# A change to a kernel

A Trainium2 kernel in raw Bass. Each change is traced through the code before it is run; then its result is given, and at the end why.

## The inputs

From the reference program:

~~~python
kernel_name = 'mk_xattn_ffn_d2_seqx_r4_cdb3c2'
~~~

The reference program's inputs, by name, type and shape:

~~~text
x: float32 [32, 128, 1024]
ctx_4096: float32 [32, 128, 1024]
L0_ffn_W_base: float32 [1024, 1024]
L0_ffn_b_base: float32 [1024]
L0_ffn_W_router: float32 [8, 1024]
L0_ffn_A_stack: float32 [8, 16, 1024]
L0_ffn_B_stack: float32 [8, 1024, 16]
L1_xattn_Wq: float32 [128, 128]
L1_xattn_bq: float32 [128]
L1_xattn_Wk: float32 [128, 128]
L1_xattn_bk: float32 [128]
L1_xattn_Wv: float32 [128, 128]
L1_xattn_bv: float32 [128]
L1_xattn_Wo: float32 [128, 128]
L1_xattn_bo: float32 [128]
L1_ffn_A: float32 [4, 16, 1024]
L1_ffn_B: float32 [4, 1024, 16]
L1_ffn_Wr: float32 [4, 1024]
~~~

## The kernel

This version passes the check below. Parts that the changes do not touch are left out, as marked.

~~~python
import math
from contextlib import ExitStack
import numpy as np
import concourse.bass as bass
from concourse import mybir
F32 = mybir.dt.float32
F16 = mybir.dt.float16
BF16 = mybir.dt.bfloat16
ALU = mybir.AluOpType
ACT = mybir.ActivationFunctionType
AX_X = mybir.AxisListType.X
P = 128
# ... lines 13 to 17 left out
W_SCALE = 256.0
class Signal:
    def __init__(self, sem, per):
        self.sem = sem
        self.per = per
    def after(self, b, k=None):
        return b * self.per + (self.per if k is None else k)
def spectral_tables():
    n = P
    half = n // 2
# ... lines 28 to 33 left out
    scale = np.full((half, 1), 2.0 / n)
    scale[0] = 1.0 / n
# ... lines 36 to 46 left out
    tables = [fwd, corr_1, corr_2, weights_re, weights_im, agg_re, agg_im]
# ... lines 48 to 50 left out
(CTX_FWD, CTX_RE, CTX_IM, CTX_K, CTX_V) = range(5)
def first(b):
    return isinstance(b, int) and b == 0
def early(b):
    return isinstance(b, int) and b < 2
def words(t):
    v = t.bitcast(F16)
# ... lines 58 to 64 stand in the diff
# ... lines 65 to 68 left out
    HEADS, WINDOW = 8, 16
    HD = P // HEADS
    QB = 16
    NBLK = D // QB
    KEYS = 2 * QB
    PAD = WINDOW // 2
    NG = 4
    GB = NBLK // NG
# ... lines 77 to 81 left out
    with ctx:
        def sb(name, shape, dt=F32):
            return ctx.enter_context(nc.sbuf_tensor(name, shape, dt))
# ... lines 85 to 92 left out
        def signal(name, per=1):
            return Signal(ctx.enter_context(nc.semaphore(name)), per)
        tab = sb("tab", [P, 7, P])
        w_ctx_h = sb("w_ctx_h", [P, 5, P], F16)
        w_ctx_l = sb("w_ctx_l", [P, 5, P], F16)
        ident = sb("ident", [P, P])
# ... lines 99 to 105 stand in the diff
        w_ra0_h = sb("w_ra0_h", [P, KT, E0 + P], F16)
# ... lines 107 to 110 left out
        bias_att = sb("bias_att", [P, 4])
# ... lines 112 to 116 left out
        ctx_f = x_res
        ctx_hl = sb("ctx_hl", [P, 2, 2, D], F16)
# ... lines 119 to 133 left out
        x_b = sb("x_b", [P, D])
        xn_b = sb("xn_b", [P, D])
# ... lines 136 to 141 left out
        q_diag = sb("q_diag", [P, NBLK, P])
        v_diag = sb("v_diag", [P, 2, NBLK // 2, 2, P // 2])
        x_c = sb("x_c", [P, 2, D])
# ... lines 145 to 147 left out
        rows_c = sb("rows_c", [P, D])
# ... lines 149 to 151 left out
        q_hl = sc[:, :, :, :].rearrange("p a n k -> p (a n k)")
        v_t = [even_words[:, :], p_hl[:, :, :, :].rearrange("p a n k -> p (a n k)")]
        xt_c = sc_t[:, :, :, :].rearrange("p a n k -> p (a n k)")
        xn_c = v_t[1]
# ... lines 156 to 172 left out
        ln_lead = [little(1) for n in range(4)]
# ... lines 174 to 178 left out
        one = little(1)
# ... lines 180 to 187 left out
        pb_all, pc_all = flat(pb[:, :, :]), flat(pc[:, :, :])
# ... lines 189 to 193 left out
        tab_in = signal("tab_in")
        const_in = signal("const_in")
        w_in = signal("w_in")
        const_set = signal("const_set")
        power_set = signal("power_set")
        ctxw_in = signal("ctxw_in")
# ... lines 200 to 206 stand in the diff
        xres_in = signal("xres_in", 16)
        ctx_read = signal("ctx_read", 16)
        ctxh_out = signal("ctxh_out")
# ... lines 210 to 216 left out
        ln_rs = [signal(f"ln_rs{n}") for n in range(4)]
# ... lines 218 to 220 left out
        mm_ctx = signal("mm_ctx")
        mm_q = signal("mm_q")
        v_out = signal("v_out", 3)
        mm_vagg = signal("mm_vagg", 2)
# ... lines 225 to 241 left out
        prod_w = signal("prod_w", 4)
        sum_w = signal("sum_w", 2)
# ... lines 244 to 263 left out
        bias_added = signal("bias_added")
        x2_out = signal("x2_out")
        x4_out = signal("x4_out", 2)
        mm_k = signal("mm_k")
        mm_v = signal("mm_v")
# ... lines 269 to 274 left out
# ... lines 275 to 283 stand in the diff
# ... lines 284 to 292 left out
# ... lines 293 to 299 stand in the diff
        CONSTS_SET = 9
        SPLITS = 4
        WEIGHTS_SPLIT = SPLITS + 3
# ... lines 303 to 313 left out
        def during(i):
            return lambda lag: 0 <= i - lag < BATCH
# ... lines 316 to 367 left out
            def step(i, live):
                if live(1):
                    load_x_res(i - 1)
                if live(2):
                    place_values(i - 2, 0)
                if live(-1) and not first(i):
                    load_x(i + 1)
                if live(2):
                    place_values(i - 2, 1)
                if live(-1):
                    load_ctx(i + 1)
                if live(3):
                    store(i - 3)
# ... lines 381 to 384 left out
        def _(pe):
# ... lines 386 to 391 left out
            def project_ctx(n, slot, table):
                high, low = ctx_hl[:, slot, 0, :], ctx_hl[:, slot, 1, :]
                for h in range(2):
                    cols = slice(h * HALF, (h + 1) * HALF)
                    mm(pa[:, n + h, :], w_ctx_h[:, table, :], high[:, cols], start=True, stop=False)
# ... lines 397 to 410 stand in the diff
                project(pa, 2, xn_a, tab[:, FWD, :]).then_inc(mm_q.sem, 1)
            def a_corr(b, h):
# ... lines 413 to 415 left out
                for j in range(4 * h, 4 * h + 4):
                    place = pa[:, h, (j % 4) * P:(j % 4 + 1) * P]
# ... lines 418 to 430 stand in the diff
# ... lines 431 to 433 left out
                for j in range(KT):
                    place = pa[:, 2 + j // 4, (j % 4) * P:(j % 4 + 1) * P]
# ... lines 436 to 453 left out
            def rows_to_features(b, n, ln, source, place):
# ... lines 455 to 460 left out
                for j in range(KT):
                    last = nc.tensor.transpose(place[:, j // 4, (j % 4) * P:(j % 4 + 1) * P],
                                               source[:, j * P:(j + 1) * P], ident[:, :])
                    if j % 4 == 3:
                        last.then_inc(tr_x[n].sem, 1)
# ... lines 466 to 471 stand in the diff
                    cols = slice(j * P, (j + 1) * P)
                    for rows, weights in ((xt_h, w_ra0_h), (xt_h, w_ra0_l), (xt_l, w_ra0_h)):
# ... lines 474 to 477 left out
            def b_base(b, h, part):
                if h == 0 and part == 0:
                    pe.wait_ge(midt_out[0].sem, midt_out[0].after(b))
                for j in range(part * KT // 2, (part + 1) * KT // 2):
                    cols = slice(j * P, (j + 1) * P)
                    for m, (rows, weights) in enumerate(((xt_h, w_base_h), (xt_h, w_base_l), (xt_l, w_base_h))):
                        mm(pb[:, h, :], rows[:, cols], weights[:, j, h * HALF:(h + 1) * HALF],
                           start=(j == 0 and m == 0), stop=False)
# ... lines 486 to 492 left out
            def b_mid(b):
                pe.wait_ge(midl_out[0].sem, midl_out[0].after(b))
# ... lines 495 to 516 stand in the diff
# ... lines 517 to 521 left out
                for i in range(GB):
                    blk = g * GB + i
                    place = pc[:, 0, i * KEYS:(i + 1) * KEYS]
# ... lines 525 to 560 left out
            def c_delta(b):
                pe.wait_ge(midt_out[1].sem, midt_out[1].after(b))
                for h in range(2):
                    cols = slice(h * HALF, (h + 1) * HALF)
# ... lines 565 to 577 stand in the diff
                if live(2):
                    b_base(i - 2, 1, 1)
                    b_mid(i - 2)
# ... lines 581 to 587 stand in the diff
                if live(2):
                    b_base(i - 2, 0, 1)
# ... lines 590 to 608 left out
                if live(3):
# ... lines 610 to 616 stand in the diff
                    a_query(i)
                if live(1):
                    rows_to_features(i - 1, 0, 1, xn_b, pb)
                if live(2):
# ... lines 621 to 639 stand in the diff
                return nc.scalar.activation(dst, src, ACT.Copy)
            def a_norm_rows(b):
                act.wait_ge(ln_shift.sem, ln_shift.after(b))
                if not first(b):
                    act.wait_ge(mm_wre.sem, mm_wre.after(b - 1))
# ... lines 645 to 656 stand in the diff
                    act.wait_ge(sum_w.sem, sum_w.after(b - 1, 1))
                for half in range(2):
                    rows = slice(half * P // 2, (half + 1) * P // 2)
                    other = slice((1 - half) * P // 2, (2 - half) * P // 2)
                    copy(v_im[rows, :], pa_lo[other, :]).then_inc(v_out.sem, 1)
                if not first(b):
                    act.wait_ge(sum_w.sem, sum_w.after(b - 1))
                copy(v_re[:, :], pa_lo).then_inc(v_out.sem, 1)
            def a_values_long(b, n):
# ... lines 666 to 678 stand in the diff
                for j in range(4 * h, 4 * h + 4):
                    nc.scalar.activation(prob[:, j, :], pa[:, h, (j % 4) * P:(j % 4 + 1) * P], ACT.Exp,
                                         bias=neg_max[:, j:j + 1]).then_inc(exp_out.sem, 1)
            def a_transposed(b, h):
                act.wait_ge(tr_w.sem, tr_w.after(b, h + 1))
                copy(wt[:, h * HALF:(h + 1) * HALF], pa[:, 2 + h, :]).then_inc(wt_out.sem, 1)
            def b_features(b, h):
                if h == 0 and not first(b):
                    act.wait_ge(v_placed.sem, v_placed.after(b - 1))
# ... lines 688 to 693 stand in the diff
                nc.scalar.activation(k_h[:, PAD:PAD + D], pa_hi, ACT.Identity, bias=bias_att[:, 1:2])\
                    .then_inc(kh_out.sem, 1)
            v_halves = words(v_pad[:, :])
            def b_values(b):
                act.wait_ge(mm_v.sem, mm_v.after(b))
                if not first(b):
                    act.wait_ge(vt_out.sem, vt_out.after(b - 1))
                nc.scalar.activation(v_halves[:, PAD:PAD + D, HI], pa_hi, ACT.Identity,
                                     bias=bias_att[:, 2:3]).then_inc(vh_out.sem, 1)
            def b_queries(b):
                act.wait_ge(mm_qq.sem, mm_qq.after(b))
                if not first(b):
# ... lines 706 to 723 stand in the diff
                                     bias=lg_neg[n][:, :]).then_inc(gt_exp[n].sem, 1)
            def experts_mid(b, n):
                act.wait_ge(tr_mid[n].sem, tr_mid[n].after(b))
                if n == 0:
                    copy(mid0_t[:, :, :].rearrange("p a t -> p (a t)"), mid0_place).then_inc(midt_out[0].sem, 1)
                else:
                    copy(mid1_t[:, :], mid1_place).then_inc(midt_out[1].sem, 1)
# ... lines 731 to 751 left out
            def split_weights():
# ... lines 753 to 758 left out
                nc.scalar.activation(w_ra0_h[:, :, :].rearrange("p k n -> p (k n)"), ra0_f32, ACT.Copy,
# ... lines 760 to 768 stand in the diff
# ... lines 769 to 793 left out
                if live(3):
# ... lines 795 to 801 stand in the diff
                    c_attended(i - 3, 2)
                    c_attended(i - 3, 3)
                if live(1):
# ... lines 805 to 813 stand in the diff
# ... lines 814 to 817 left out
# ... lines 818 to 848 stand in the diff
            def layer_norm(b, n, rows):
                for h in range(2):
                    v.bn_stats(bn[n][:, h, :], rows[:, h * HALF:(h + 1) * HALF]).then_inc(ln_bn[n].sem, 1)
# ... lines 852 to 859 left out
            def normalise(b, n, rows, place):
                if n in (2, 3):
                    dve.wait_ge(ln_mean[n].sem, ln_mean[n].after(b))
                dve.wait_ge(ln_rs[n].sem, ln_rs[n].after(b))
                v.tensor_scalar(place[:, :], rows, mv[n][:, 0:1], rs_y[n][:, :],
                                ALU.subtract, ALU.mult).then_inc(ln_out[n].sem, 1)
# ... lines 866 to 919 left out
            def a_residual(b):
# ... lines 921 to 924 left out
                v.tensor_tensor(x_b[:, :], pa_lo, x_res[:, :], ALU.add).then_inc(x1_out.sem, 1)
# ... lines 926 to 949 stand in the diff
            def low_half(place, source, column, high, signal):
# ... lines 951 to 956 stand in the diff
                dve.wait_ge(vh_out.sem, vh_out.after(b))
                low_half(v_halves[:, PAD:PAD + D, LO], pa_hi, 2, v_halves[:, PAD:PAD + D, HI], vl_out)
            def b_values(b, odd):
                if odd == 0:
                    dve.wait_ge(vl_out.sem, vl_out.after(b))
                    dve.wait_ge(mm_ffn[0].sem, mm_ffn[0].after(b))
                elif not first(b):
                    dve.wait_ge(tr_x[1].sem, tr_x[1].after(b - 1))
                v.transpose(v_t[odd], v_pad[:, odd * QB:odd * QB + D]).then_inc(vt_out.sem, 1)
# ... lines 966 to 1018 left out
            def c_sums(b, g):
                blocks = slice(g * GB, (g + 1) * GB)
                dve.wait_ge(sc_exp.sem, sc_exp.after(b, g + 1))
                v.tensor_reduce(sc_sum[:, blocks], sc[:, g % 2, :, :], AX_X, ALU.add).then_inc(sum_out.sem, 1)
                dve.wait_ge(sum_out.sem, sum_out.after(b, g + 1))
                v.reciprocal(sc_rec[:, blocks], sc_sum[:, blocks]).then_inc(srec_out.sem, 1)
            def c_transpose(b, g):
                dve.wait_ge(pl_out.sem, pl_out.after(b, g + 1))
                if g >= 2:
# ... lines 1028 to 1037 stand in the diff
                normalise(b, 3, rows_c[:, :], xn_c)
            def c_result(b, h):
                dve.wait_ge(mm_ffn[1].sem, mm_ffn[1].after(b))
                cols = slice(h * HALF, (h + 1) * HALF)
                v.scalar_tensor_tensor(out=rows_c[:, cols], in0=pc[:, h, :], scalar=1.0 / W_SCALE,
                                       in1=rows_c[:, cols], op0=ALU.mult, op1=ALU.add).then_inc(x4_out.sem, 1)
            def split_weights(parts):
# ... lines 1045 to 1047 left out
                for part in parts:
                    quarter = min(part, SPLITS - 1)
                    cols = slice(quarter * KT * D // SPLITS, (quarter + 1) * KT * D // SPLITS)
                    place, high, whole = [
# ... lines 1052 to 1055 left out
                        (w_b1_l0[low, :], w_b1_hh[low, :], b1_f32[low, :])][max(0, part - SPLITS + 1)]
# ... lines 1057 to 1063 stand in the diff
                    gates(i - 1, 0, pb, E0)
# ... lines 1065 to 1086 left out
                    b_values_low(i - 1)
# ... lines 1088 to 1104 stand in the diff
                if live(2):
# ... lines 1106 to 1120 left out
                    variance(i, 1)
# ... lines 1122 to 1128 stand in the diff
                    a_product(i + 1)
# ... lines 1130 to 1152 left out
            v.memset(lg[0][:, :], GONE).then_inc(const_set.sem, 1)
            v.memset(lg[1][:, :], GONE).then_inc(const_set.sem, 1)
            v.memset(k_h[:, :], 0.0).then_inc(const_set.sem, 1)
            v.memset(k_l[:, :], 0.0).then_inc(const_set.sem, 1)
            v.memset(v_pad[:, :], 0.0).then_inc(const_set.sem, 1)
            v.memset(w_b1_l0[E1 * RANK:P, :], 0.0).then_inc(const_set.sem, 1)
            dve.wait_ge(ctxw_hi.sem, 1)
# ... lines 1160 to 1168 stand in the diff
            def root(b, n):
                pool.wait_ge(ln_mv[n].sem, ln_mv[n].after(b))
                g_.tensor_tensor(rs_v[n][:, :], mv[n][:, 1:2], rs_eps[:, :], ALU.add).then_inc(ln_eps[n].sem, 1)
# ... lines 1172 to 1176 left out
                if n == 0:
                    pool.wait_ge(ln_less.sem, ln_less.after(b))
                    pool.wait_ge(ln_rs[0].sem, ln_rs[0].after(b))
                    g_.tensor_tensor(rs_shift[:, :], rs_less[:, :], rs_y[0][:, :], ALU.mult)\
                        .then_inc(ln_shift.sem, 1)
            def b_bias(b):
                if first(b):
# ... lines 1184 to 1192 stand in the diff
                g_.tensor_tensor([agg_re, agg_im][n], [agg_re, agg_im][n], [v_im, v_re][n][:, :],
                                 [ALU.add, ALU.subtract][n]).then_inc(sum_w.sem, 1)
# ... lines 1195 to 1199 left out
            def a_normalise(b):
                pool.wait_ge(rec_out.sem, rec_out.after(b))
# ... lines 1202 to 1222 stand in the diff
                g_.tensor_tensor(sc[:, g % 2, :, :], sc[:, g % 2, :, :],
                                 sc_rec[:, blocks].unsqueeze(2).to_broadcast([P, GB, KEYS]), ALU.mult)\
                    .then_inc(p_out.sem, 1)
# ... lines 1226 to 1249 stand in the diff
                    c_normalise(i - 1, 1)
                    c_low(i - 1, 1)
                    c_normalise(i - 1, 2)
                    c_low(i - 1, 2)
                    c_normalise(i - 1, 3)
                    c_low(i - 1, 3)
# ... lines 1256 to 1262 stand in the diff
                if live(1):
                    root(i - 1, 3)
# ... lines 1265 to 1286 stand in the diff
    from concourse.bass_utils import run_bass_kernel_spmd as run
    f = {k: np.asarray(v) for k, v in inputs.items()}
    def tiles(w):
        return w.T.reshape(8, 128, -1).transpose(1, 0, 2)
# ... lines 1291 to 1297 stand in the diff
        "spectra": spectral_tables()[0],
# ... lines 1299 to 1305 stand in the diff
        "b0": f["L0_ffn_B_stack"].transpose(0, 2, 1).reshape(128, 1024),
        "wqo": np.stack([f["L1_xattn_Wq"].T, f["L1_xattn_Wo"].T[channels]], 1),
# ... lines 1308 to 1322 left out
~~~

## The check

Each version is built for the chip and then run in the instruction-level simulator with its race detector on. The run must end, and the outputs must be finite and agree with the reference within bounds. A version can fail by a data race, a semaphore race, a deadlock, NaN or inf, wrong values, a read of memory that it has not written, or a refusal by the build. The simulator fills memory that was never written with NaN and refuses most reads of bytes that still belong to an earlier tile.

## Change 1, to the kernel above

~~~diff
--- before.py
+++ after.py
@@ -58,7 +58,7 @@
     names = " ".join("abc"[:len(v.shape) - 1])
     return v.rearrange(f"{names} (n two) -> {names} n two", two=2)
 LO, HI = 0, 1
-def build(nc, x, ctx_in, spectra, ctx_w, identity, band, parity, base_w, base_b, ra0, b0, wqo, biases,
+def build(nc, x, ctx_in, spectra, ctx_w, identity, band, one_head, base_w, base_b, ra0, b0, wqo, biases,
           ra1, b1, out):
     BATCH, _, D = x.shape
     KT = D // P
@@ -99,7 +99,7 @@
         ident_bf = sb("ident_bf", [P, P], BF16)
         band_mask = sb("band_mask", [P, KEYS])
         band_bf = sb("band_bf", [P, KEYS], BF16)
-        par = sb("par", [P, 2])
+        own = sb("own", [P, HEADS])
         w_base_h = sb("w_base_h", [P, KT, D], F16)
         w_base_l = sb("w_base_l", [P, KT, D], F16)
         bias_base = sb("bias_base", [P, D])
@@ -200,7 +200,6 @@
         ctxw_hi = signal("ctxw_hi")
         ctxw_lo = signal("ctxw_lo")
         vdiag_set = signal("vdiag_set")
-        qdiag_set = signal("qdiag_set")
         w_hi = signal("w_hi")
         w_lo = signal("w_lo")
         x_in = signal("x_in", 16)
@@ -275,9 +274,8 @@
         ql_out = signal("ql_out")
         vt_out = signal("vt_out", 2)
         PAIRS = HEADS // 2
-        POOL_PAIR = PAIRS - 1
         v_placed = signal("v_placed", 16 * 2 * PAIRS)
-        qd_out = signal("qd_out", 4 * (PAIRS - 1))
+        qd_out = signal("qd_out", 2 * (HEADS - 2))
         qd_pool = signal("qd_pool", 4)
         mm_sc = signal("mm_sc", NG)
         max_out = signal("max_out", NG)
@@ -293,7 +291,7 @@
         av_out = signal("av_out", 2 * NG)
         mm_o = signal("mm_o")
         x3_out = signal("x3_out")
-        tables = [(tab, spectra), (ident, identity), (band_mask, band), (par, parity)]
+        tables = [(tab, spectra), (ident, identity), (band_mask, band), (own, one_head)]
         consts = [(w_att, wqo), (bias_att, biases), (w_ra1, ra1)]
         TABLES_IN = 16 * len(tables)
         CONSTS_IN = 16 * (len(consts) + 1)
@@ -397,14 +395,16 @@
                     mm(pa[:, n + h, :], w_ctx_h[:, table, :], low[:, cols], start=False, stop=False)
                     last = mm(pa[:, n + h, :], w_ctx_l[:, table, :], high[:, cols], start=False, stop=True)
                 return last
-            def a_context(b, slot):
+            def a_context(b):
                 if first(b):
                     pe.wait_ge(ctxw_lo.sem, 1)
                 pe.wait_ge(ctxl_out.sem, ctxl_out.after(b))
                 if not first(b):
                     pe.wait_ge(x1_out.sem, x1_out.after(b - 1))
-                project_ctx(0, slot, CTX_FWD).then_inc(mm_ctx.sem, 1)
+                project_ctx(0, b % 2, CTX_FWD).then_inc(mm_ctx.sem, 1)
             def a_query(b):
+                if first(b):
+                    pe.wait_ge(tab_in.sem, TABLES_IN)
                 if not first(b):
                     pe.wait_ge(prod_w.sem, prod_w.after(b - 1))
                 pe.wait_ge(ln_out[0].sem, ln_out[0].after(b))
@@ -418,13 +418,13 @@
                     mm(place, c1[:, j * P:(j + 1) * P], tab[:, CORR_1, :], start=True, stop=False)
                     last = mm(place, c2[:, j * P:(j + 1) * P], tab[:, CORR_2, :], start=False, stop=True)
                 last.then_inc(mm_corr.sem, 1)
-            def a_context_long(b, n, slot):
+            def a_context_long(b, n):
                 if n == 0:
                     pe.wait_ge(prod_q.sem, prod_q.after(b))
                     pe.wait_ge(prod_q2.sem, prod_q2.after(b))
                 else:
                     pe.wait_ge(vagg_out.sem, vagg_out.after(b, n))
-                project_ctx(2, slot, [CTX_RE, CTX_IM][n]).then_inc(mm_vagg.sem, 1)
+                project_ctx(2, b % 2, [CTX_RE, CTX_IM][n]).then_inc(mm_vagg.sem, 1)
             def a_transpose(b):
                 pe.wait_ge(prob_out.sem, prob_out.after(b))
                 if first(b):
@@ -466,6 +466,7 @@
             def b_router(b):
                 if first(b):
                     pe.wait_ge(w_lo.sem, WEIGHTS_SPLIT)
+                    pe.wait_ge(const_set.sem, CONSTS_SET)
                 pe.wait_ge(xtl_out.sem, xtl_out.after(b))
                 n = 0
                 for j in range(KT):
@@ -495,22 +496,24 @@
                 nc.tensor.transpose(mid0_place[:, 0:P], mid_hl[0][:, 0, :], ident_h[:, :])
                 nc.tensor.transpose(mid0_place[:, P:2 * P], mid_hl[0][:, 1, :], ident_h[:, :])\
                     .then_inc(tr_mid[0].sem, 1)
-            def b_keys(b, slot):
+            def b_keys(b):
                 if last_a(b):
                     pe.wait_ge(prod_w.sem, prod_w.after(b))
                 else:
                     pe.wait_ge(vagg_out.sem, vagg_out.after(b + 1))
-                project_ctx(2, slot, CTX_K).then_inc(mm_k.sem, 1)
-            def b_values(b, slot):
+                project_ctx(2, b % 2, CTX_K).then_inc(mm_k.sem, 1)
+            def b_values(b):
                 pe.wait_ge(kl_out.sem, kl_out.after(b))
-                project_ctx(2, slot, CTX_V).then_inc(mm_v.sem, 1)
+                project_ctx(2, b % 2, CTX_V).then_inc(mm_v.sem, 1)
             def b_queries(b):
+                if first(b):
+                    pe.wait_ge(const_in.sem, CONSTS_IN)
                 pe.wait_ge(ln_out[2].sem, ln_out[2].after(b))
                 project(pb, 0, xn_b, w_att[:, 0, :]).then_inc(mm_qq.sem, 1)
             q_halves = words(q_diag[:, :, :])
             def c_scores(b, g):
                 if g % 2 == 0:
-                    pe.wait_ge(qd_out.sem, qd_out.after(b, (g // 2 + 1) * 2 * (PAIRS - 1)))
+                    pe.wait_ge(qd_out.sem, qd_out.after(b, (g // 2 + 1) * (HEADS - 2)))
                     pe.wait_ge(qd_pool.sem, qd_pool.after(b, (g // 2 + 1) * 2))
                 if g == 0:
                     if not first(b):
@@ -565,13 +568,13 @@
                     mm(pc[:, h, :], mid1_t[:, :], w_b1_hh[:, cols], start=True, stop=False)
                     last = mm(pc[:, h, :], mid1_t[:, :], w_b1_l0[:, cols], start=False, stop=True)
                 last.then_inc(mm_ffn[1].sem, 1)
-            def step(i, odd, live):
+            def step(i, live):
                 if live(2):
                     b_router(i - 2)
                 if live(3):
                     c_attend(i - 3, 0)
                 if live(2):
-                    b_keys(i - 2, odd)
+                    b_keys(i - 2)
                     b_base(i - 2, 1, 0)
                 if live(3):
                     c_scores(i - 3, 3)
@@ -581,7 +584,7 @@
                 if live(3):
                     c_attend(i - 3, 1)
                 if live(2):
-                    b_values(i - 2, odd)
+                    b_values(i - 2)
                     b_base(i - 2, 0, 0)
                 if live(3):
                     c_attend(i - 3, 2)
@@ -610,7 +613,7 @@
                     c_mid(i - 3)
                     c_delta(i - 3)
                 if live(0):
-                    a_context(i, odd)
+                    a_context(i)
                 if live(2):
                     c_scores(i - 2, 0)
                 if live(0):
@@ -621,19 +624,14 @@
                     c_scores(i - 2, 1)
                 if live(0):
                     a_corr(i, 0)
-                    a_context_long(i, 0, odd)
+                    a_context_long(i, 0)
                     a_corr(i, 1)
                 if live(2):
                     c_scores(i - 2, 2)
                 if live(0):
-                    a_context_long(i, 1, odd)
+                    a_context_long(i, 1)
             for i in range(-2, BATCH + 4):
-                if i == 0:
-                    pe.wait_ge(tab_in.sem, TABLES_IN)
-                if i == 1:
-                    pe.wait_ge(const_in.sem, CONSTS_IN)
-                    pe.wait_ge(const_set.sem, CONSTS_SET)
-                step(i, i % 2, during(i))
+                step(i, during(i))
         @block.scalar
         def _(act):
             def copy(dst, src):
@@ -645,12 +643,12 @@
                     act.wait_ge(mm_wim.sem, mm_wim.after(b - 1))
                 nc.scalar.activation(xn_a[:, :], x_a[:, :], ACT.Identity, bias=rs_shift[:, :],
                                      scale=rs_y[0][:, :]).then_inc(ln_out[0].sem, 1)
-            def ctx_high(b, slot):
+            def ctx_high(b):
                 act.wait_ge(ctx_read.sem, ctx_read.after(b))
                 if not early(b):
                     act.wait_ge(mm_k.sem, mm_k.after(b - 2))
                     act.wait_ge(mm_v.sem, mm_v.after(b - 2))
-                copy(ctx_hl[:, slot, 0, :], ctx_f[:, :]).then_inc(ctxh_out.sem, 1)
+                copy(ctx_hl[:, b % 2, 0, :], ctx_f[:, :]).then_inc(ctxh_out.sem, 1)
             def a_values(b):
                 act.wait_ge(mm_ctx.sem, mm_ctx.after(b))
                 if not first(b):
@@ -666,13 +664,13 @@
                 act.wait_ge(mm_vagg.sem, mm_vagg.after(b, n + 1))
                 act.wait_ge([prod_q, prod_q2][n].sem, [prod_q, prod_q2][n].after(b))
                 copy([v_re, v_im][n][:, :], pa_hi).then_inc(vagg_out.sem, 1)
-            def spread(b, n, rows, place, slot):
+            def spread(b, n, rows, place):
                 act.wait_ge(ln_part[n].sem, ln_part[n].after(b))
                 if n == 2:
                     act.wait_ge(tr_x[0].sem, tr_x[0].after(b))
                 else:
                     act.wait_ge(pt_out.sem, pt_out.after(b))
-                nc.scalar.activation(place[:, :], rows[:, slot, :] if n == 2 else rows[:, :], ACT.Square, bias=ln_lead[n][:, :], scale=-D ** -0.5,
+                nc.scalar.activation(place[:, :], rows[:, b % 2, :] if n == 2 else rows[:, :], ACT.Square, bias=ln_lead[n][:, :], scale=-D ** -0.5,
                                      accum_out=mv[n][:, 1:2]).then_inc(ln_mv[n].sem, 1)
             def a_exp(b, h):
                 act.wait_ge(negmax_out.sem, negmax_out.after(b))
@@ -688,6 +686,9 @@
                 act.wait_ge(tr_x[0].sem, tr_x[0].after(b, h + 1))
                 copy(xt_h[:, h * HALF:(h + 1) * HALF], pb[:, h, :]).then_inc(xt_out[0].sem, 1)
             def b_keys(b):
+                if first(b):
+                    act.wait_ge(const_set.sem, CONSTS_SET)
+                    act.wait_ge(const_in.sem, CONSTS_IN)
                 act.wait_ge(mm_k.sem, mm_k.after(b))
                 if not first(b):
                     act.wait_ge(mm_sc.sem, mm_sc.after(b - 1))
@@ -706,18 +707,18 @@
                     act.wait_ge(pl_out.sem, pl_out.after(b - 1))
                 nc.scalar.activation(words(q_hl)[:, :, HI], pb_all, ACT.Identity, bias=bias_att[:, 0:1])\
                     .then_inc(qh_out.sem, 1)
-            def b_query_blocks(b, pair, a, half):
-                if pair == 0 and a == 0:
+            def b_query_blocks(b, head, half):
+                if head == 0:
                     act.wait_ge(ql_out.sem, ql_out.after(b))
-                    act.wait_ge(qdiag_set.sem, 1)
-                    if not first(b):
+                    if first(b):
+                        act.wait_ge(w_lo.sem, WEIGHTS_SPLIT)
+                        act.wait_ge(tab_in.sem, TABLES_IN)
+                    else:
                         act.wait_ge(mm_sc.sem, mm_sc.after(b - 1, 2 * half + 2))
-                rows = slice(32 * pair, 32 * pair + 32)
                 blocks = slice(half * NBLK // 2, (half + 1) * NBLK // 2)
-                source = q_hl[rows, :].rearrange("p (n t) -> p n t", t=QB)[:, blocks]
-                col = (2 * pair + a) * QB
-                nc.scalar.activation(q_diag[rows, blocks, col:col + QB], source, ACT.Copy,
-                                     scale=par[rows, a:a + 1]).then_inc(qd_out.sem, 1)
+                nc.scalar.activation(q_diag[:, blocks, head * QB:(head + 1) * QB],
+                                     q_hl.rearrange("p (n t) -> p n t", t=QB)[:, blocks], ACT.Copy,
+                                     scale=own[:, head:head + 1]).then_inc(qd_out.sem, 1)
             def experts_exp(b, n, source, experts):
                 act.wait_ge(top2_neg[n].sem, top2_neg[n].after(b))
                 nc.scalar.activation(source[:, 0, EXP_AT:EXP_AT + experts], lg[n][:, 0:experts], ACT.Exp,
@@ -760,9 +761,9 @@
                                      scale=W_SCALE).then_inc(w_hi.sem, 1)
                 for part, whole in ((w_b0_h, b0_f32), (w_b1_hh, b1_f32)):
                     nc.scalar.activation(part[:, :], whole, ACT.Copy, scale=W_SCALE).then_inc(w_hi.sem, 1)
-            def step(i, odd, live):
-                if live(3):
-                    b_query_blocks(i - 3, 1, 1, 1)
+            def step(i, live):
+                if live(3):
+                    b_query_blocks(i - 3, 3, 1)
                     c_exp(i - 3, 0)
                 if live(2):
                     b_features(i - 2, 0)
@@ -795,7 +796,7 @@
                     c_attended(i - 3, 1)
                     c_high(i - 3, 3)
                 if live(0):
-                    ctx_high(i, odd)
+                    ctx_high(i)
                 if live(2):
                     b_values(i - 2)
                 if live(3):
@@ -805,9 +806,9 @@
                     a_transposed(i - 1, 0)
                     a_transposed(i - 1, 1)
                 if live(2):
-                    spread(i - 2, 2, x_c, xn_b, odd)
-                if live(3):
-                    spread(i - 3, 3, rows_c, xn_c, 1 - odd)
+                    spread(i - 2, 2, x_c, xn_b)
+                if live(3):
+                    spread(i - 3, 3, rows_c, xn_c)
                 if live(0):
                     a_norm_rows(i)
                 if live(3):
@@ -818,31 +819,27 @@
                 if live(3):
                     experts_exp(i - 3, 1, pc, E1)
                 if live(2):
-                    b_query_blocks(i - 2, 0, 0, 0)
-                    b_query_blocks(i - 2, 2, 1, 0)
-                    b_query_blocks(i - 2, 0, 1, 0)
+                    b_query_blocks(i - 2, 0, 0)
+                    b_query_blocks(i - 2, 5, 0)
+                    b_query_blocks(i - 2, 1, 0)
                 if live(3):
                     experts_mid(i - 3, 1)
                 if live(2):
-                    b_query_blocks(i - 2, 1, 1, 0)
-                    b_query_blocks(i - 2, 2, 0, 0)
-                    b_query_blocks(i - 2, 1, 0, 0)
-                    b_query_blocks(i - 2, 0, 0, 1)
-                    b_query_blocks(i - 2, 0, 1, 1)
-                    b_query_blocks(i - 2, 1, 0, 1)
+                    b_query_blocks(i - 2, 3, 0)
+                    b_query_blocks(i - 2, 4, 0)
+                    b_query_blocks(i - 2, 2, 0)
+                    b_query_blocks(i - 2, 0, 1)
+                    b_query_blocks(i - 2, 1, 1)
+                    b_query_blocks(i - 2, 2, 1)
                 if live(0):
                     a_values(i)
                 if live(2):
-                    b_query_blocks(i - 2, 2, 0, 1)
-                    b_query_blocks(i - 2, 2, 1, 1)
+                    b_query_blocks(i - 2, 4, 1)
+                    b_query_blocks(i - 2, 5, 1)
             act.wait_ge(ctxw_in.sem, 16)
             copy(w_ctx_h[:, :, :].rearrange("p n c -> p (n c)"), ctx_w_f32).then_inc(ctxw_hi.sem, 1)
             for i in range(-2, BATCH + 4):
-                if i == 1:
-                    act.wait_ge(tab_in.sem, TABLES_IN)
-                    act.wait_ge(const_set.sem, CONSTS_SET)
-                    act.wait_ge(const_in.sem, CONSTS_IN)
-                step(i, i % 2, during(i))
+                step(i, during(i))
         @block.vector
         def _(dve):
             v = nc.vector
@@ -926,24 +923,24 @@
             def b_norm(b, n, before):
                 dve.wait_ge(before.sem, before.after(b))
                 layer_norm(b, n, x_b)
-            def b_norm_rows(b, n, slot):
+            def b_norm_rows(b, n):
                 if n == 1:
                     if not first(b):
                         dve.wait_ge(mm_qq.sem, mm_qq.after(b - 1))
                 else:
                     dve.wait_ge(tr_x[0].sem, tr_x[0].after(b))
-                normalise(b, n, x_b[:, :] if n == 1 else x_c[:, slot, :], xn_b)
+                normalise(b, n, x_b[:, :] if n == 1 else x_c[:, b % 2, :], xn_b)
             def b_features(b, h):
                 cols = slice(h * HALF, (h + 1) * HALF)
                 dve.wait_ge(xt_out[0].sem, xt_out[0].after(b, h + 1))
                 v.tensor_tensor(xt_l[:, cols], pb[:, h, :], xt_h[:, cols], ALU.subtract)\
                     .then_inc(xtl_out.sem, 1)
-            def b_base(b, slot):
+            def b_base(b):
                 dve.wait_ge(mm_ffn[0].sem, mm_ffn[0].after(b))
                 dve.wait_ge(bias_added.sem, bias_added.after(b))
                 if not early(b):
                     dve.wait_ge(x3_out.sem, x3_out.after(b - 2))
-                v.scalar_tensor_tensor(out=x_c[:, slot, :], in0=pb_all, scalar=1.0 / W_SCALE, in1=x_b[:, :],
+                v.scalar_tensor_tensor(out=x_c[:, b % 2, :], in0=pb_all, scalar=1.0 / W_SCALE, in1=x_b[:, :],
                                        op0=ALU.mult, op1=ALU.add, accum_out=ln_sum[2][:, :])\
                     .then_inc(x2_out.sem, 1)
             v_halves = words(v_pad[:, :])
@@ -951,6 +948,8 @@
                 v.scalar_tensor_tensor(out=place, in0=source, scalar=bias_att[:, column:column + 1], in1=high,
                                        op0=ALU.add, op1=ALU.subtract).then_inc(signal.sem, 1)
             def b_keys(b):
+                if first(b):
+                    dve.wait_ge(const_in.sem, CONSTS_IN)
                 dve.wait_ge(kh_out.sem, kh_out.after(b))
                 low_half(k_l[:, PAD:PAD + D], pa_hi, 1, k_h[:, PAD:PAD + D], kl_out)
             def b_values_low(b):
@@ -1028,10 +1027,10 @@
                     dve.wait_ge(mm_av.sem, mm_av.after(b, g - 1))
                 v.transpose(sc_t[:, g % 2, :, :].rearrange("p n k -> p (n k)"),
                             p_hl[:, g % 2, :, :].rearrange("p n k -> p (n k)")).then_inc(pt_out.sem, 1)
-            def c_attention_residual(b, slot):
+            def c_attention_residual(b):
                 dve.wait_ge(mm_o.sem, mm_o.after(b))
                 dve.wait_ge(x2_out.sem, x2_out.after(b))
-                v.scalar_tensor_tensor(out=rows_c[:, :], in0=pc_all, scalar=bias_att[:, 3:4], in1=x_c[:, slot, :],
+                v.scalar_tensor_tensor(out=rows_c[:, :], in0=pc_all, scalar=bias_att[:, 3:4], in1=x_c[:, b % 2, :],
                                        op0=ALU.add, op1=ALU.add, accum_out=ln_sum[3][:, :])\
                     .then_inc(x3_out.sem, 1)
             def c_norm_rows(b):
@@ -1057,7 +1056,7 @@
                     dve.wait_ge(w_hi.sem, part + 1)
                     v.scalar_tensor_tensor(out=place, in0=whole, scalar=W_SCALE, in1=high, op0=ALU.mult,
                                            op1=ALU.subtract).then_inc(w_lo.sem, 1)
-            def step(i, odd, live):
+            def step(i, live):
                 if live(2):
                     c_subtract(i - 2, 2)
                 if live(1):
@@ -1088,17 +1087,17 @@
                 if live(-1):
                     a_norm(i + 1)
                 if live(1):
-                    b_base(i - 1, 1 - odd)
+                    b_base(i - 1)
                 if live(-1):
                     variance(i + 1, 0)
                 if live(1):
                     mean(i - 1, 2, x2_out)
                     b_values(i - 1, 0)
                 if live(2):
-                    c_attention_residual(i - 2, odd)
+                    c_attention_residual(i - 2)
                     mean(i - 2, 3, x3_out)
                 if live(1):
-                    b_norm_rows(i - 1, 2, 1 - odd)
+                    b_norm_rows(i - 1, 2)
                 if live(0):
                     a_products(i, 0)
                     a_products(i, 1)
@@ -1122,7 +1121,7 @@
                 if live(1):
                     c_scores(i - 1, 0)
                 if live(0):
-                    b_norm_rows(i, 1, odd)
+                    b_norm_rows(i, 1)
                 if live(1):
                     c_subtract(i - 1, 0)
                 if live(-1):
@@ -1160,9 +1159,7 @@
             v.tensor_tensor(w_ctx_l[:, :, :].rearrange("p n c -> p (n c)"), ctx_w_f32,
                             w_ctx_h[:, :, :].rearrange("p n c -> p (n c)"), ALU.subtract).then_inc(ctxw_lo.sem, 1)
             for i in range(-2, BATCH + 4):
-                if i == 1:
-                    dve.wait_ge(const_in.sem, CONSTS_IN)
-                step(i, i % 2, during(i))
+                step(i, during(i))
         @block.gpsimd
         def _(pool):
             g_ = nc.gpsimd
@@ -1184,9 +1181,9 @@
                     pool.wait_ge(const_in.sem, CONSTS_IN)
                 pool.wait_ge(ln_out[1].sem, ln_out[1].after(b))
                 g_.tensor_tensor(x_b[:, :], x_b[:, :], bias_base[:, :], ALU.add).then_inc(bias_added.sem, 1)
-            def ctx_low(b, slot):
+            def ctx_low(b):
                 pool.wait_ge(ctxh_out.sem, ctxh_out.after(b))
-                g_.tensor_tensor(ctx_hl[:, slot, 1, :], ctx_f[:, :], ctx_hl[:, slot, 0, :], ALU.subtract)\
+                g_.tensor_tensor(ctx_hl[:, b % 2, 1, :], ctx_f[:, :], ctx_hl[:, b % 2, 0, :], ALU.subtract)\
                     .then_inc(ctxl_out.sem, 1)
             def a_sum(b, n):
                 pool.wait_ge(prod_w.sem, prod_w.after(b, n + 3))
@@ -1202,21 +1199,19 @@
                 g_.tensor_tensor(prob[:, :, :], prob[:, :, :],
                                  rec_w[:, :].unsqueeze(2).to_broadcast([P, KT, P]), ALU.mult)\
                     .then_inc(prob_out.sem, 1)
-            pool_rows = slice(32 * POOL_PAIR, 32 * POOL_PAIR + 32)
-            def b_query_blocks(b, a, half):
-                if first(b) and a == 0 and half == 0:
-                    pool.wait_ge(qdiag_set.sem, 1)
-                if a == 0:
+            def b_query_blocks(b, head, half):
+                if head == HEADS - 2:
                     pool.wait_ge(ql_out.sem, ql_out.after(b))
-                    if not first(b):
+                    if first(b):
+                        pool.wait_ge(w_lo.sem, WEIGHTS_SPLIT)
+                        pool.wait_ge(tab_in.sem, TABLES_IN)
+                    else:
                         pool.wait_ge(mm_sc.sem, mm_sc.after(b - 1, 2 * half + 2))
-                col = (2 * POOL_PAIR + a) * QB
                 blocks = slice(half * NBLK // 2, (half + 1) * NBLK // 2)
-                g_.tensor_tensor(q_diag[pool_rows, blocks, col:col + QB],
-                                 q_hl[pool_rows, :].rearrange("p (n t) -> p n t", t=QB)[:, blocks],
-                                 par[pool_rows, a:a + 1].unsqueeze(2).to_broadcast([32, NBLK // 2, QB]),
+                g_.tensor_tensor(q_diag[:, blocks, head * QB:(head + 1) * QB],
+                                 q_hl.rearrange("p (n t) -> p n t", t=QB)[:, blocks],
+                                 own[:, head:head + 1].unsqueeze(2).to_broadcast([P, NBLK // 2, QB]),
                                  ALU.mult).then_inc(qd_pool.sem, 1)
-                pool.wait_ge(qd_pool.sem, qd_pool.after(b, 2 * half + a + 1))
             def c_normalise(b, g):
                 blocks = slice(g * GB, (g + 1) * GB)
                 pool.wait_ge(srec_out.sem, srec_out.after(b, g + 1))
@@ -1226,24 +1221,15 @@
             def clear_values():
                 pool.wait_ge(w_lo.sem, WEIGHTS_SPLIT)
                 g_.memset(v_diag[:, :, :, :, :], 0.0).then_inc(vdiag_set.sem, 1)
-            def clear_queries():
-                pool.wait_ge(w_lo.sem, WEIGHTS_SPLIT)
-                g_.memset(q_diag[:, :, :], 0.0).then_inc(qdiag_set.sem, 1)
-            def step(i, odd, live):
-                if live(1):
-                    b_query_blocks(i - 1, 1, 1)
+            def step(i, live):
+                if live(1):
+                    b_query_blocks(i - 1, 7, 1)
                 if live(0):
                     root(i, 1)
                 if first(i - 0):
                     clear_values()
                 if live(0):
                     b_bias(i)
-                if first(i - 0):
-                    clear_queries()
-                if live(0):
-                    pool.wait_ge(bias_added.sem, bias_added.after(i))
-                if live(0):
-                    pool.wait_ge(ln_rs[1].sem, ln_rs[1].after(i))
                 if live(1):
                     c_normalise(i - 1, 0)
                     c_low(i - 1, 0)
@@ -1256,7 +1242,7 @@
                 if live(-1):
                     a_normalise(i + 1)
                 if live(-2):
-                    ctx_low(i + 2, odd)
+                    ctx_low(i + 2)
                     root(i + 2, 0)
                 if live(0):
                     root(i, 2)
@@ -1265,22 +1251,13 @@
                 if live(-1):
                     a_sum(i + 1, 0)
                     a_sum(i + 1, 1)
-                if live(-1):
-                    pool.wait_ge(sum_w.sem, sum_w.after(i + 1, 2))
-                if live(-1):
-                    pool.wait_ge(sum_w.sem, sum_w.after(i + 1, 1))
-                if live(1):
-                    pool.wait_ge(ln_rs[3].sem, ln_rs[3].after(i - 1))
-                if live(0):
-                    b_query_blocks(i, 0, 0)
-                    b_query_blocks(i, 1, 0)
-                    b_query_blocks(i, 0, 1)
+                if live(0):
+                    b_query_blocks(i, 6, 0)
+                    b_query_blocks(i, 7, 0)
+                    b_query_blocks(i, 6, 1)
             pool.wait_ge(power_set.sem, 3)
             for i in range(-2, BATCH + 4):
-                if i == 0:
-                    pool.wait_ge(tab_in.sem, TABLES_IN)
-                    pool.wait_ge(const_set.sem, CONSTS_SET)
-                step(i, i % 2, during(i))
+                step(i, during(i))
 _OUTS = [((32, 128, 1024), "float32")]
 def kernel(**inputs):
     import concourse.bacc as bacc
@@ -1291,7 +1268,6 @@
     head_order = [2 * pair + a for a in range(2) for pair in range(4)]
     channels = np.concatenate([np.arange(16 * h, 16 * h + 16) for h in head_order])
     key = np.arange(32)[None, :] - (np.arange(128) % 16)[:, None]
-    odd_head = (np.arange(128) // 16) % 2
     data = {
         "x": f["x"],
         "ctx_in": f["ctx_4096"],
@@ -1299,7 +1275,7 @@
         "ctx_w": np.concatenate([spectral_tables()[1], np.stack([f["L1_xattn_Wk"].T, f["L1_xattn_Wv"].T], 1)], 1),
         "identity": np.eye(128, dtype=np.float32),
         "band": np.where((key >= 0) & (key < 16), 0.0, GONE).astype(np.float32),
-        "parity": np.stack([1 - odd_head, odd_head], 1).astype(np.float32),
+        "one_head": (np.arange(128)[:, None] // 16 == np.arange(8)).astype(np.float32),
         "base_w": tiles(f["L0_ffn_W_base"]),
         "base_b": f["L0_ffn_b_base"],
         "ra0": tiles(np.concatenate([f["L0_ffn_W_router"], f["L0_ffn_A_stack"].reshape(128, 1024)])),
~~~

### Trace

1. The diff in order.
- `parity` becomes `one_head`; `par` [P, 2] becomes `own` [P, 8], loaded on `tab_in`.
- `qdiag_set` and `POOL_PAIR` go; `qd_out` is `2 * (HEADS - 2)` per batch.
- PE: `slot` becomes `b % 2`; the `tab_in`, `const_set` and `const_in` waits move into `a_query`, `b_router` and `b_queries`; `c_scores` gets a new count expression.
- ACT: `b % 2`; waits move into `b_keys`; `b_query_blocks` writes `q_diag[:, blocks, head*16:(head+1)*16]` on 128 partitions.
- DVE: `b % 2`; the `const_in` wait moves into `b_keys`.
- Pool: `b % 2`; `b_query_blocks` covers heads 6 and 7 on 128 partitions and loses its trailing `qd_pool` wait. `clear_queries` goes, as do waits on `bias_added`, `ln_rs[1]`, `sum_w` (two), `ln_rs[3]`, `tab_in` and `const_set`.
- Host: `one_head[p, h] = (p // 16 == h)`.

2. Slots. Calls with batch i, i-2 or i+2 passed `odd = i % 2`, equal to `b % 2`. DVE `b_base(i - 1, 1 - odd)`: at i = 1, b = 0 and slot 0; at i = 2, b = 1 and slot 1. `spread(i - 3, 3, ...)` ignores its slot for n = 3, and `b_norm_rows(i, 1)` reads `x_b`. Every slot index is unchanged.

3. Counts. `qd_out` per batch was 4·3 = 12 and is 2·6 = 12. ACT issues heads 0, 5, 1, 3, 4, 2 of half 0 (6), then 0, 1, 2, 4, 5 of half 1 and head 3 in the next step (6). `c_scores` waits for 12b+6 at g = 0 and 12b+12 at g = 2: 6 and 12 for b = 0, 378 and 384 for b = 31. Pool issues (6,0), (7,0), (6,1), then (7,1) in the next step: 4 per batch, and PE waits for 4b+2 and 4b+4. `TABLES_IN` stays 64.

4. Values and coverage of `q_diag`. Before, rows 32·pair..+32 of column block 2·pair+a held q times `par`, and the memset left the rest zero. Now column block `head` holds q on partitions 16·head..+16 and q·0 elsewhere, the same matrix for finite q. Does dropping the memset leave unwritten bytes? Eight heads × 16 columns = 128 columns, two halves × 32 blocks = 64 blocks, 128 partitions: every element is written before the matching `c_scores` wait passes. `q_hl` holds f16 pairs read as f32; the high half sets the exponent, so q·0 is a finite zero and both halves read as zero.

5. Operand legality. ACT takes `own[:, head:head + 1]` as a [128, 1] f32 scale from SBUF. Pool's three operands are SBUF f32 of shape [128, 32, 16], all starting at partition 0. `own` grows by 24 bytes per partition.

6. First access by the query-block writers. Both writers wait on `w_lo` ≥ 7 and `tab_in` ≥ 64 at batch 0 in their first call (head 0 on ACT, head 6 on Pool), and later calls issue behind those waits. That covers the DMA of `own` and the staging that `clear_queries` waited out. Whether anything else aliases `q_diag` is in left-out lines. Reads of `q_hl` follow `ql_out.after(b)`; overwrites follow `mm_sc.after(b - 1, 2 * half + 2)`. ACT and Pool write disjoint columns.

7. Moved PE waits. In step 0 the printed order is `a_context(0)`, which uses `w_ctx_h/l` behind `ctxw_lo`, then `a_query(0)`, the first printed user of `tab`, which now waits on `tab_in`. `ident` users follow it. `b_router(0)` opens step 2 with `const_set` ≥ 9, ahead of `c_delta`, the reader of the memset `w_b1_l0`. `w_att` is read in `b_queries` behind `const_in`. `CONSTS_IN` counts one DMA beyond `consts`; Pool's `b_bias` waits on it for `bias_base`, so the count of 64 fits. ACT's `b_keys(0)` waits on `const_set` before writing `k_h`. Its position against ACT's `b_values(0)` is in left-out lines, but `b_values` waits on `mm_v`, which follows `kl_out`, which follows `kh_out`. That chain orders the `v_pad` write. DVE's `b_keys` holds the `const_in` wait for `bias_att`.

8. Removed Pool waits on `tab_in` and `const_set` at i = 0. The printed `const_set` memsets cover `lg`, `k_h`, `k_l`, `v_pad` and `w_b1_l0`, none of which a printed Pool instruction touches. The other three increments and the `power_set` writes are left out. `root(i + 2, 0)` already ran at i = -2 behind `power_set` alone, so its constants `rs_eps` and the like do not depend on the removed wait.

9. Removed Pool waits on Pool's own semaphores. These ordered nothing on the issue side but made Pool observe its own completions. The Trainium skill, GPSIMD Engine Reference, states that consecutive Pool instructions are no barrier between Q7 cores. A semaphore race can arise if two increments with no order between them can be in flight when another engine waits on an intermediate count.
- `bias_added`: one increment per batch. The next `b_bias(b+1)` waits on `ln_out[1].after(b+1)`; DVE issues that normalise in step b+1 after `b_base(b)`, which waited on `bias_added.after(b)`. Ordered.
- `ln_rs[1]`, `ln_rs[3]`: one per batch. `root(b+1, n)` waits on `ln_mv[n]`, produced after DVE's `normalise(b, n)` waited on `ln_rs[n].after(b)`; for n = 3 the path runs through `ln_part` to `spread`, whose producer lines are left out.
- `sum_w`: `a_sum(b, 0)` and `a_sum(b, 1)` issue back to back, and ACT waits on `sum_w.after(b - 1, 1)`. The removed waits stood after both calls, so they never separated the pair. Their remaining role is taken in step 11.

10. `qd_pool`. Before, each increment was waited out before the next op. Now (6,0), (7,0), (6,1) issue with no self-wait, and PE waits for 4b+2. Can (6,1) supply the second increment while (7,0) is unfinished? Between (7,0) and (6,1) stand only waits on `ql_out` and, for b > 0, `mm_sc.after(b - 1, 4)`. The same page says core k serves its own 16 partitions of every instruction, starts instruction N+1 when it finishes its share of N, and that an instruction completes when all eight cores are done with writes drained. All three ops now span 128 partitions, so every core takes part in each, in FIFO order per core. Completion of (6,1) therefore needs each core to have passed through (7,0) first. The count 4b+2 is reached by (6,0) and (7,0). The page does not say how the detector treats same-engine increments; the printed `a_sum` pair and the three `v_out` increments have the same form, which is consistent but is not the closing argument.

11. Pool hazards across steps. `a_sum(b+1, n)` rewrites `agg_re/agg_im` behind `prod_w.after(b+1, n + 3)`; DVE writes those products, and its order against the previous readers is in left-out lines that the diff leaves alone. The query blocks share no buffer with `a_sum` or `root`. The rewrite of `q_hl` (an alias of `sc`) by `c_subtract` follows `qd_out` and `qd_pool`; those counts are unchanged. (6,·) of batch b+1 overwrites its columns behind `mm_sc.after(b, ·)`, which implies batch b's writes finished; (7,·) issues behind the same wait.

12. Deadlock. Each moved wait comes later in its stream than before. The new `w_lo` waits in the query blocks were already implied by `qdiag_set`, which followed `w_lo` ≥ 7. No wait on `qdiag_set` remains, so no cycle is added.

13. Weighing. Slots, counts and values match, and no certain fault shows in the printed lines. The riskiest new access is PE's read of half 0 of `q_diag` at `qd_pool` = 4b+2 with three Pool ops unseparated; `pe.wait_ge(qd_pool.sem, qd_pool.after(b, (g // 2 + 1) * 2))` closes it, given per-core order over 128 partitions. A possible report there would be a semaphore race; a data race through a left-out user of a constant ranks next. The version is expected to pass.

Verdict before the run: it passes the check (chance of passing: 66 in 100).

### Result

The version passed the check. It also gave the right result on a Trainium2 chip.

## Why change 1 passed

A near version failed with a data race:

~~~text
RaceCondition: Serialization hazard (Pool instruction with Q7 core 6 reading SBUF partitions 96-111 then Pool instruction with Q7 core 0 reading SBUF partitions 96-111): the earlier instruction is Pool instruction #33 and engine Pool is only synchronized with Pool instructions through #31 when the current instruction issues; two Q7 cores both reading, or both writing, the same 16 SBUF partitions at the same time can corrupt data and hang the Pool engine (seen on trn2 hardware). Make the Pool engine wait for the earlier instruction's completion before it issues the current one.
Earlier instruction:
[cut]
~~~

From that version to this one (the hunks that bear on the fault; 12 others are left out):

~~~diff
--- before.py
+++ after.py
@@ -276,7 +275,6 @@
         vt_out = signal("vt_out", 2)
         PAIRS = HEADS // 2
-        POOL_PAIR = PAIRS - 1
         v_placed = signal("v_placed", 16 * 2 * PAIRS)
-        qd_out = signal("qd_out", 4 * (PAIRS - 1))
+        qd_out = signal("qd_out", 2 * (HEADS - 2))
         qd_pool = signal("qd_pool", 4)
         mm_sc = signal("mm_sc", NG)
@@ -1203,18 +1200,16 @@
                                  rec_w[:, :].unsqueeze(2).to_broadcast([P, KT, P]), ALU.mult)\
                     .then_inc(prob_out.sem, 1)
-            pool_rows = slice(32 * POOL_PAIR, 32 * POOL_PAIR + 32)
-            def b_query_blocks(b, a, half):
-                if first(b) and a == 0 and half == 0:
-                    pool.wait_ge(qdiag_set.sem, 1)
-                    pool.wait_ge(tab_in.sem, TABLES_IN)
-                if a == 0:
+            def b_query_blocks(b, head, half):
+                if head == HEADS - 2:
                     pool.wait_ge(ql_out.sem, ql_out.after(b))
-                    if not first(b):
+                    if first(b):
+                        pool.wait_ge(w_lo.sem, WEIGHTS_SPLIT)
+                        pool.wait_ge(tab_in.sem, TABLES_IN)
+                    else:
                         pool.wait_ge(mm_sc.sem, mm_sc.after(b - 1, 2 * half + 2))
-                col = (2 * POOL_PAIR + a) * QB
                 blocks = slice(half * NBLK // 2, (half + 1) * NBLK // 2)
-                g_.tensor_tensor(q_diag[pool_rows, blocks, col:col + QB],
-                                 q_hl[pool_rows, :].rearrange("p (n t) -> p n t", t=QB)[:, blocks],
-                                 par[pool_rows, a:a + 1].unsqueeze(2).to_broadcast([32, NBLK // 2, QB]),
+                g_.tensor_tensor(q_diag[:, blocks, head * QB:(head + 1) * QB],
+                                 q_hl.rearrange("p (n t) -> p n t", t=QB)[:, blocks],
+                                 own[:, head:head + 1].unsqueeze(2).to_broadcast([P, NBLK // 2, QB]),
                                  ALU.mult).then_inc(qd_pool.sem, 1)
             def c_normalise(b, g):
@@ -1263,7 +1253,7 @@
                     a_sum(i + 1, 1)
                 if live(0):
-                    b_query_blocks(i, 0, 0)
-                    b_query_blocks(i, 1, 0)
-                    b_query_blocks(i, 0, 1)
+                    b_query_blocks(i, 6, 0)
+                    b_query_blocks(i, 7, 0)
+                    b_query_blocks(i, 6, 1)
             pool.wait_ge(power_set.sem, 3)
             for i in range(-2, BATCH + 4):
~~~

The weakest place is the removal of Pool's waits on its own semaphores around `b_query_blocks`. The deciding rule comes from the message: two Q7 cores must not both read, or both write, the same 16 partitions at once. Cores are counted from the operand's start partition.

The near version kept `pool_rows = slice(32 * POOL_PAIR, 32 * POOL_PAIR + 32)`, partitions 96 to 127, so core 0 read 96-111. In a 128-partition instruction core 6 reads them. There `b_query_blocks(i, 0, 0)` follows `a_sum(i + 1, 1)` with no Pool self-wait that covers that `a_sum`. Core 0 on 96-111 needs an operand that starts at partition 96, and among the printed Pool instructions only the query blocks have one. The message is cut before it names the pair; #33 is likely an `a_sum` or `root` instruction; Pool was synchronized only through #31.

`pool_rows` also stands in the original kernel. It was protected there by the waits on `sum_w` and `ln_rs[3]` before the blocks, and by `pool.wait_ge(qd_pool.sem, qd_pool.after(b, 2 * half + a + 1))` after each block.

This version holds because the Pool operands `q_diag[:, blocks, head * QB:(head + 1) * QB]`, `q_hl` and `own[:, head:head + 1]` start at partition 0 and span 128. Partitions 96-111 stay with core 6, as in the neighbouring instructions, so no second core reaches them. The chip run was also right.

The trace in hindsight. The forecast was right, by a partly different cause. Step 10 held the deciding fact, "All three ops now span 128 partitions", but applied it only to the `qd_pool` count and missed the two-core hazard.

Step 9 is false in "ordered nothing on the issue side": those waits held back the next Pool instruction until earlier ones completed. Step 10 is false in "only waits on `ql_out` and, for b > 0, `mm_sc`": at b = 0, (6,1) also waits on `w_lo` ≥ 7 and `tab_in` ≥ 64. Step 11's "share no buffer" closes nothing, since the hazard goes by partitions.

Steps 6, 7, 8, 9 and 11 rested on left-out lines. Neither race that step 13 ranked was reported.

To carry over. When a change removes Pool's waits on its own semaphores, work out which core serves which partitions in each neighbouring Pool instruction, counting from the operand's start partition. Instructions that put different cores on the same 16 partitions, both reading or both writing, need a completion wait or an explicit drain between them, even with no shared buffer.
